# A change to a kernel

A Trainium2 kernel in raw Bass. Each change is traced through the code before it is run; then its result is given, and at the end why.

## The inputs

The reference program's inputs, by name, type and shape:

~~~text
x: float32 [6250, 128]
src: int32 [106250]
dst: int32 [106250]
edge_attr_128: float32 [106250, 128]
edge_weight: float32 [106250]
L0_gnn_W1: float32 [3, 128, 128]
L0_gnn_b1: float32 [3, 128]
L0_gnn_g1: float32 [3, 128]
L0_gnn_be1: float32 [3, 128]
L0_gnn_W2: float32 [3, 128, 128]
L0_gnn_b2: float32 [3, 128]
L0_gnn_gbn: float32 [2, 128]
L0_gnn_bbn: float32 [2, 128]
L1_gnn_W1: float32 [128, 128]
L1_gnn_b1: float32 [128]
L1_gnn_W2: float32 [128, 128]
L1_gnn_b2: float32 [128]
L2_gnn_W_l: float32 [128, 128]
L2_gnn_b_l: float32 [128]
L2_gnn_W_r: float32 [128, 128]
L2_gnn_gamma: float32 [128]
L2_gnn_beta: float32 [128]
L3_gnn_W_pool: float32 [128, 128]
L3_gnn_b_pool: float32 [128]
L3_gnn_W1_self: float32 [128, 128]
L3_gnn_W1_neigh: float32 [128, 128]
L3_gnn_b1: float32 [128]
L3_gnn_W2_self: float32 [128, 128]
L3_gnn_W2_neigh: float32 [128, 128]
L3_gnn_b2: float32 [128]
~~~

## The kernel

This version passes the check below. Parts that the changes do not touch are left out, as marked.

~~~python
import numpy as np
from contextlib import ExitStack
import concourse.bass as bass
from concourse import mybir
N = 6250
E = 106250
D = 128
GT = 8
G = 2 * -(-E // (2 * 128 * GT))
T = G * GT
EP = T * 128
GE = GT * 128
W = 128
NCOPY = 4
NR = N + 150
BLK = 625
NBLK = N // BLK
TN = 125
TPB = BLK // TN
YW = D + 1
BIG = 3.0e38
MAX_PASS = 4
BN_EPS = 1e-5
NORM_EPS = 1e-12
def build_program(nc, a, out):
    F32, I32, BF16 = mybir.dt.float32, mybir.dt.int32, mybir.dt.bfloat16
    ALU, ACT, AX = mybir.AluOpType, mybir.ActivationFunctionType, mybir.AxisListType
    ctx = ExitStack()
    with ctx:
        def sb(name, shape, dt=F32):
            return ctx.enter_context(nc.sbuf_tensor(name, shape, dt))
        def sem(name):
            return ctx.enter_context(nc.semaphore(name))
        table = nc.dram_tensor("table", [NR, D], F32).ap()
        ysum = [nc.dram_tensor(f"ysum{k}", [NR, YW], F32).ap() for k in range(NCOPY)]
        start_penalty = nc.dram_tensor("start_penalty", [G, GE], F32).ap()
        X = sb("X", [128, N])
        H = sb("H", [128, N + W])
        A = sb("A", [128, N + W])
        B = sb("B", [128, N])
        DEG = sb("DEG", [128, N + W])
        WS = H
        gbuf = [sb(f"gbuf{b}", [128, GT, D]) for b in range(2)]
        sel = [sb(f"sel{b}", [128, GT, W]) for b in range(2)]
        SS = [sb(f"SS{b}", [128, BLK]) for b in range(2)]
        ST = [sb(f"ST{b}", [128, TPB, D]) for b in range(2)]
        src_i = sb("src_i", [128, T + 2 * GT], I32)
# ... lines 48 to 55 left out
        ident = sb("ident", [128, 128])
# ... lines 57 to 65 left out
        cf = sb("cf", [128, 5])
# ... lines 67 to 70 left out
        wt = {n: weights[:, i, :] for i, n in enumerate(wnames)}
        vec = {n: vectors[:, i:i + 1] for i, n in enumerate(vnames)}
# ... lines 73 to 80 left out
        before = B[:, 0:GE].rearrange("p (k e) -> p k e", k=GT)
# ... lines 82 to 102 left out
        PS = ctx.enter_context(nc.psum_tensor("PS", [128, 4096], F32))
        blk_ps = [PS[:, 1024 * b:1024 * b + BLK] for b in range(2)]
        row_ps = [PS[:, 2048 + 1024 * b:2048 + 1024 * b + TPB * 128] for b in range(2)]
# ... lines 106 to 125 left out
        ysum_zeroed = sem("ysum_zeroed")
# ... lines 127 to 131 left out
        pass_clear = sem("pass_clear")
# ... lines 133 to 138 left out
        lin_src = sem("lin_src")
        lin_full = sem("lin_full")
        lin_taken = sem("lin_taken")
        aff_done = sem("aff_done")
# ... lines 143 to 146 left out
        ss_ready = sem("ss_ready")
        ss_kept = sem("ss_kept")
        rows_full = sem("rows_full")
        rows_staged = sem("rows_staged")
# ... lines 151 to 171 left out
        scattered = [sem(f"scattered{k}") for k in range(NCOPY)]
# ... lines 173 to 180 left out
        def cols(i, b):
            return bass.ds(i * (2 * BLK) + b * BLK, BLK)
        def tiles(i, b, ahead=0):
            return bass.ds(i * (2 * GT) + (b + ahead) * GT, GT)
        def bc(col, n):
            return col.to_broadcast([128, n])
        def rows_written(eng, n):
            for b in range(2):
                eng.wait_ge(rows_out[b], 16 * (NBLK // 2) * n)
# ... lines 190 to 206 left out
        def q_sel(q):
            return q * (G + 1) - (1 if q > MAX_PASS else 0)
        def gathered_value(q, i):
            return i * (16 * GT) + 16 * GT * (1 + q * (G // 2))
        def pe_sum(pe, q, extra=None):
# ... lines 212 to 226 left out
        def pe_max(pe, q):
            def weigh(i, b):
                pe.wait_ge(gathered[b], gathered_value(q, i))
                pe.wait_ge(diag_ready, i * 2 + (b + 1))
                pe.wait_ge(scanned, i * 2 + (b + 1))
                for k in range(GT):
                    last = nc.tensor.matmul(msg_ps[b][:, k * 128:(k + 1) * 128], gbuf[b][:, k, :],
                                            diag[:, k, :], start=True, stop=True)
                last.then_inc(msg_full, 1)
            def ends(i, b):
                pe.wait_ge(scanned, i * 2 + (b + 3))
                pe.wait_ge(rev_kept, i * 2 + (b + 1))
                for k in range(GT):
                    last = nc.tensor.transpose(rev_ps[:, k * 128:(k + 1) * 128],
                                               scan[b][:, k * 128:(k + 1) * 128], ident[:, :])
                last.then_inc(rev_full, 1)
                pe.wait_ge(rev_kept, i * 2 + (b + 2))
                pe.wait_ge(sel_ready, q_sel(q) + i * 2 + (b + 1))
                pe.wait_ge(placed, q * G + i * 2 + (b + 1))
                for k in range(GT):
                    last = nc.tensor.matmul(agg_ps[b], scan_rows[:, k, :], sel[b][:, k, :],
                                            start=(k == 0), stop=(k == GT - 1))
                last.then_inc(summed, 1)
            weigh(0, 0)
            with pe.Fori(0, G // 2 - 1) as i:
                weigh(i, 1)
                ends(i, 0)
                weigh(i + 1, 0)
                ends(i, 1)
            weigh(G // 2 - 1, 1)
            ends(G // 2 - 1, 0)
            ends(G // 2 - 1, 1)
            pe.wait_ge(placed, G * (q + 1) + 2)
        def act_max(act):
            def diagonals(i, b):
                act.wait_ge(msg_full, i * 2 + (b + 2))
                for k in range(GT):
                    last = nc.scalar.activation(diag[:, k, :], ident[:, :], ACT.Copy,
                                                scale=ew[:, bass.ds(i * (2 * GT) + (b * GT + k), 1)])
                last.then_inc(diag_ready, 1)
            def keep(i, b):
                act.wait_ge(rev_full, i * 2 + (b + 1))
                act.wait_ge(summed, MAX_PASS * G + i * 2 + (b + 2))
                nc.scalar.activation(scan_rows_flat, rev_ps, ACT.Copy).then_inc(rev_kept, 1)
            diagonals(0, 0)
            with act.Fori(0, G // 2 - 1) as i:
                diagonals(i, 1)
                keep(i, 0)
                diagonals(i + 1, 0)
                keep(i, 1)
            diagonals(G // 2 - 1, 1)
            keep(G // 2 - 1, 0)
            keep(G // 2 - 1, 1)
        def dve_max(dve, q, clears):
            fill_first(dve)
            dve_clear(dve)
            dve.wait_ge(pass_clear, clears)
            with dve.Fori(0, G // 2) as i:
                for b in range(2):
# ... lines 286 to 290 left out
                    nc.vector.tensor_tensor_scan(scan[b], pen[b], msg_ps[b], scan[1 - b][:, GE - 1:GE],
                                                 ALU.add, ALU.max).then_inc(scanned, 1)
                    fill_slots(dve, i, b, 2)
                    build_sel(dve, sel[b], at, is_end).then_inc(sel_ready, 1)
                    dve.wait_ge(summed, q * G + i * 2 + (b + 3))
                    dve.wait_ge(placed, q * G + i * 2 + (b + 2))
                    nc.vector.tensor_tensor(out=A[:, bass.ds(base, W)], in0=A[:, bass.ds(base, W)],
                                            in1=agg_ps[b], op=ALU.add).then_inc(placed, 1)
            dve.wait_ge(placed, 2 + G * (q + 1))
        def sp_max(sp):
            with sp.Fori(0, G // 2) as i:
                for b in range(2):
                    sp.wait_ge(scanned, i * 2 + (b + 1))
                    sp.dma_start(pen[b], start_penalty[bass.ds(i * 2 + b, 1), :].to_broadcast([128, GE])
                                 ).then_inc(pen_in[b], 16)
        def dve_clear(dve, extra=None):
            nc.vector.memset(A[:, :], 0.0).then_inc(pass_clear, 1)
            if extra is not None:
                nc.vector.memset(extra[:, :], 0.0).then_inc(pass_clear, 1)
        def fill_slots(dve, i, b, ahead):
            nc.vector.tensor_copy(idx_slot[b][:, :], src_i[:, tiles(i, b, ahead)]).then_inc(idx_ready, 1)
        def fill_first(dve):
            for b in range(2):
                nc.vector.tensor_copy(idx_slot[b][:, :], src_i[:, b * GT:(b + 1) * GT]).then_inc(idx_ready, 1)
        def build_sel(dve, where, at, scale=None):
            if scale is None:
                return nc.vector.tensor_tensor(
                    out=where[:, :, :], in0=iota[:, :].unsqueeze(1).to_broadcast([128, GT, W]),
                    in1=keyloc[:, at(0, GT)].unsqueeze(2).to_broadcast([128, GT, W]), op=ALU.is_equal)
            for k in range(GT):
                last = nc.vector.tensor_scalar(where[:, k, :], iota[:, :], keyloc[:, at(k, 1)],
                                               scale[:, at(k, 1)], ALU.is_equal, ALU.mult)
            return last
        def dve_sum(dve, q, extra=None, scale=None, extra_cols=None, clears=0):
            def one_group(i, b, ahead):
                g = b + ahead
                at = lambda k, n: bass.ds(i * (2 * GT) + (g * GT + k), n)
                if extra_cols is not None:
                    nc.vector.tensor_copy(col_slot[g % 2][:, :], extra_cols[:, at(0, GT)])
                build_sel(dve, sel[g % 2], at, scale).then_inc(sel_ready, 1)
            fill_first(dve)
            dve_clear(dve, extra)
            one_group(0, 0, 0)
            dve.wait_ge(pass_clear, clears)
            with dve.Fori(0, G // 2) as i:
                for b in range(2):
                    base = dve.value_load(base_i[0:1, bass.ds(i * 2 + b, 1)], min_val=0, max_val=N)
                    one_group(i, b, 1)
                    dve.wait_ge(summed, q * G + i * 2 + (b + 3))
                    fill_slots(dve, i, b, 2)
                    dve.wait_ge(placed, q * G + i * 2 + (b + 2))
                    last = nc.vector.tensor_tensor(out=A[:, bass.ds(base, W)], in0=A[:, bass.ds(base, W)],
                                                   in1=agg_ps[b], op=ALU.add)
                    if extra is not None:
                        last = nc.vector.tensor_tensor(out=extra[:, bass.ds(base, W)],
                                                       in0=extra[:, bass.ds(base, W)],
                                                       in1=extra_ps[b], op=ALU.add)
                    last.then_inc(placed, 1)
            dve.wait_ge(placed, 2 + G * (q + 1))
        def block_matmul(ps, left, src, i, b, start, stop):
            nc.tensor.matmul(ps[:, 0:512], left, src[:, bass.ds(i * (2 * BLK) + b * BLK, 512)],
                             start=start, stop=stop)
            return nc.tensor.matmul(ps[:, 512:BLK], left,
                                    src[:, bass.ds(i * (2 * BLK) + (b * BLK + 512), BLK - 512)],
                                    start=start, stop=stop)
        def pe_linear(pe, n, terms, after_src=None, free=None):
            with pe.Fori(0, NBLK // 2) as i:
                for b in range(2):
                    if after_src is not None:
                        pe.wait_ge(after_src[0], after_src[1] + i * 2 + (b + 1))
                    if free is not None:
                        pe.wait_ge(free[0], free[1])
                    pe.wait_ge(lin_taken, NBLK * n + i * 2 + (b + 1))
                    for j, (w, src) in enumerate(terms):
                        last = block_matmul(blk_ps[b], wt[w], src, i, b, j == 0, j == len(terms) - 1)
                    last.then_inc(lin_full, 1)
            pe.wait_ge(lin_taken, NBLK * (n + 1) + 2)
        def act_linear(act, n, func, bias, dst):
            with act.Fori(0, NBLK // 2) as i:
                for b in range(2):
                    act.wait_ge(lin_full, NBLK * n + i * 2 + (b + 1))
                    nc.scalar.activation(dst[:, cols(i, b)], blk_ps[b], func, bias=vec[bias]).then_inc(lin_taken, 1)
        def act_rows_of(act, r, src, after):
            with act.Fori(0, NBLK // 2) as i:
                for b in range(2):
                    act.wait_ge(after[0], after[1] + i * 2 + (b + 1))
                    act.wait_ge(rows_full, NBLK * r + i * 2 + (b + 1))
                    nc.scalar.activation(SS[b][:, :], src[:, cols(i, b)], ACT.Copy).then_inc(ss_ready, 1)
                    act_row(act, r, i, b)
        def act_affine(act, m, src, dst=None, ss=None):
            act.wait_ge(bn_coef, m + 1)
            def both(i):
                for b in range(2):
                    if ss is not None:
                        act.wait_ge(rows_full, NBLK * ss + i * 2 + (b + 1))
                        act.wait_ge(ss_kept, NBLK * ss + i * 2 + (b + 1))
                    ins = nc.scalar.activation(dst[:, cols(i, b)] if ss is None else SS[b][:, :],
                                               src[:, cols(i, b)], ACT.Relu, bias=cf[:, 4:5], scale=cf[:, 3:4])
                    if ss is None:
                        ins.then_inc(aff_done, 1)
                    else:
                        ins.then_inc(ss_ready, 1)
                        act_row(act, ss, i, b)
            first = 1 if ss == 0 else 0
            if first:
                both(0)
            with act.Fori(first, NBLK // 2) as i:
                both(i)
        def dve_stats(dve, n, s, src):
            with dve.Fori(0, NBLK // 2) as i:
                for b in range(2):
                    dve.wait_ge(lin_taken, NBLK * n + i * 2 + (b + 3))
                    for h, (lo, w) in enumerate(((0, 313), (313, 312))):
                        nc.vector.bn_stats(stats[:, bass.ds(i * 4 + (2 * b + h), 1), :].rearrange("p a s -> p (a s)"),
                                           src[:, bass.ds(i * (2 * BLK) + (b * BLK + lo), w)]
                                           ).then_inc(stats_done, 1)
        def dve_batchnorm(dve, m, gamma, beta):
            dve.wait_ge(stats_done, 2 * NBLK * (m + 1))
            nc.vector.bn_aggr(mv[:, :], stats[:, :, :].rearrange("p a s -> p (a s)")).then_inc(bn_var, 1)
            dve.wait_ge(bn_sd, m + 1)
            link(dve, nc.vector.reciprocal(cf[:, 1:2], cf[:, 0:1]))
            link(dve, nc.vector.tensor_tensor(out=cf[:, 3:4], in0=cf[:, 1:2], in1=vec[gamma], op=ALU.mult))
            link(dve, nc.vector.tensor_tensor(out=cf[:, 2:3], in0=cf[:, 3:4], in1=mv[:, 0:1], op=ALU.mult))
            nc.vector.tensor_tensor(out=cf[:, 4:5], in0=vec[beta], in1=cf[:, 2:3],
                                    op=ALU.subtract).then_inc(bn_coef, 1)
        def act_batchnorm(act, m):
            act.wait_ge(bn_var, m + 1)
            nc.scalar.activation(cf[:, 0:1], mv[:, 1:2], ACT.Sqrt, bias=eps_bn[:, :]).then_inc(bn_sd, 1)
        def pe_rows(pe, r):
            with pe.Fori(0, NBLK // 2) as i:
                for b in range(2):
                    pe.wait_ge(ss_ready, NBLK * r + i * 2 + (b + 1))
                    pe.wait_ge(rows_staged, NBLK * r + i * 2 + (b + 1))
                    for j in range(TPB):
                        last = nc.tensor.transpose(row_ps[b][0:TN, j * 128:(j + 1) * 128],
                                                   SS[b][:, j * TN:(j + 1) * TN], ident[:, :])
                    last.then_inc(rows_full, 1)
            pe.wait_ge(rows_staged, NBLK * (r + 1) + 2)
        def act_row(act, r, i, b):
            act.wait_ge(rows_full, NBLK * r + i * 2 + (b + 3))
            if r or not isinstance(i, int):
                act.wait_ge(rows_out[b], 16 * (NBLK // 2) * r + i * 16)
            nc.scalar.activation(ST[b][0:TN, :, :], row_ps[b][0:TN, :].rearrange("p (j f) -> p j f", j=TPB),
                                 ACT.Copy).then_inc(rows_staged, 1)
        def sp_rows(sp, r, where):
            with sp.Fori(0, NBLK // 2) as i:
                for b in range(2):
                    sp.wait_ge(rows_staged, NBLK * r + i * 2 + (b + 3))
                    sp.dma_start(where[cols(i, b), :].rearrange("(j p) f -> p j f", p=TN),
                                 ST[b][0:TN, :, :]).then_inc(rows_out[b], 16)
        def dve_center(dve, n, term, after=None):
            with dve.Fori(0, NBLK // 2) as i:
                for b in range(2):
                    if after is not None:
                        dve.wait_ge(after[0], after[1] + i * 2 + (b + 1))
                    nc.vector.tensor_tensor(out=X[:, cols(i, b)], in0=X[:, cols(i, b)],
                                            in1=term[:, cols(i, b)], op=ALU.add).then_inc(added, 1)
            with dve.Fori(0, NBLK // 2) as i:
                for b in range(2):
                    dve.wait_ge(mean_full, NBLK * n + i * 2 + (b + 1))
                    nc.vector.tensor_tensor(out=X[:, cols(i, b)], in0=X[:, cols(i, b)],
                                            in1=blk_ps[b], op=ALU.subtract).then_inc(centered, 1)
        def pe_center(pe, n):
            with pe.Fori(0, NBLK // 2) as i:
                for b in range(2):
                    pe.wait_ge(added, NBLK * n + i * 2 + (b + 1))
                    pe.wait_ge(centered, NBLK * n + i * 2 + (b + 1))
                    block_matmul(blk_ps[b], mean_m[:, :], X, i, b, True, True).then_inc(mean_full, 1)
            pe.wait_ge(centered, NBLK * (n + 1) + 2)
        def act_norm(act, n, src, sq, eps, after, keep=None, rows=None):
            with act.Fori(0, NBLK // 2) as i:
                for b in range(2):
                    act.wait_ge(after[0], after[1] + i * 2 + (b + 1))
                    nc.scalar.activation(sq[:, cols(i, b)], src[:, cols(i, b)], ACT.Square).then_inc(sq_ready, 1)
            with act.Fori(0, NBLK // 2) as i:
                for b in range(2):
                    act.wait_ge(norm_full, NBLK * n + i * 2 + (b + 1))
                    nc.scalar.activation(sq[:, cols(i, b)], blk_ps[b], ACT.Sqrt, bias=eps).then_inc(sd_ready, 1)
            if rows is not None:
                with act.Fori(0, NBLK // 2) as i:
                    for b in range(2):
                        act.wait_ge(ss_ready, NBLK * rows + i * 2 + (b + 1))
                        if keep is not None:
                            nc.scalar.activation(keep[:, cols(i, b)], SS[b][:, :], ACT.Copy).then_inc(ss_kept, 1)
                        act_row(act, rows, i, b)
        def pe_norm(pe, n, sq, left):
            with pe.Fori(0, NBLK // 2) as i:
                for b in range(2):
                    pe.wait_ge(sq_ready, NBLK * n + i * 2 + (b + 1))
                    pe.wait_ge(sd_ready, NBLK * n + i * 2 + (b + 1))
                    block_matmul(blk_ps[b], left[:, :], sq, i, b, True, True).then_inc(norm_full, 1)
            pe.wait_ge(sd_ready, NBLK * (n + 1) + 2)
        def dve_norm(dve, n, src, sq, floor=None, relu=False, dst=None, rows=None, kept=None):
            with dve.Fori(0, NBLK // 2) as i:
                for b in range(2):
# ... lines 486 to 495 left out
                    if rows is not None:
                        dve.wait_ge(rows_full, NBLK * rows + i * 2 + (b + 1))
                        if kept is not None:
                            dve.wait_ge(ss_kept, kept + i * 2 + (b + 1))
                    to = SS[b][:, :] if rows is not None else dst[:, cols(i, b)]
                    if relu:
                        ins = nc.vector.scalar_tensor_tensor(out=to, in0=src[:, cols(i, b)], scalar=0.0, in1=r,
                                                             op0=ALU.max, op1=ALU.mult)
                    else:
                        ins = nc.vector.tensor_tensor(out=to, in0=src[:, cols(i, b)], in1=r, op=ALU.mult)
                    ins.then_inc(ss_ready if rows is not None else scaled, 1)
            if rows is not None:
                dve.wait_ge(ss_ready, NBLK * (rows + 1))
        def dve_times(dve, dst, other, op, tell, after=None):
            with dve.Fori(0, NBLK // 2) as i:
                for b in range(2):
                    if after is not None:
                        dve.wait_ge(after[0], after[1] + i * 2 + (b + 1))
                    nc.vector.tensor_tensor(out=dst[:, cols(i, b)], in0=dst[:, cols(i, b)],
                                            in1=other[:, cols(i, b)], op=op).then_inc(tell, 1)
        def dve_keep(dve, r):
            with dve.Fori(0, NBLK // 2) as i:
                for b in range(2):
                    dve.wait_ge(ss_ready, NBLK * r + i * 2 + (b + 1))
                    nc.vector.tensor_copy(H[:, cols(i, b)], SS[b][:, :]).then_inc(ss_kept, 1)
        chained = [0]
        def link(dve, ins):
            chained[0] += 1
            ins.then_inc(dve_chain, 1)
            dve.wait_ge(dve_chain, chained[0])
        def dve_scatter(dve):
# ... lines 527 to 558 left out
        def pe_scatter(pe):
            def key_rows(b):
                for k in range(GT):
                    last = nc.tensor.matmul(keyrow_ps[:, k * 128:(k + 1) * 128], bc(col_slot[b][:, k:k + 1], 128),
                                            ident[:, :], start=True, stop=True)
                last.then_inc(kr_full, 1)
# ... lines 565 to 567 left out
            with pe.Fori(0, G // 2) as i:
                for b in range(2):
# ... lines 570 to 581 left out
                    for k in range(GT):
                        last = nc.tensor.matmul(v_ps[:, k, 0:YW], mcount[:, k, :], xwin[b], start=True, stop=True)
                    last.then_inc(v_full, 1)
            pe.wait_ge(v_kept, G + 1)
        def act_scatter(act):
            PER_COPY = 16 * GT // NCOPY
            def one_group(i, b):
                act.wait_ge(m_full, i * 2 + (b + 3))
                act.wait_ge(v_full, i * 2 + (b + 2))
                nc.scalar.activation(mcount, m_ps.rearrange("p (k e) -> p k e", k=GT), ACT.Copy).then_inc(m_kept, 1)
                act.wait_ge(v_full, i * 2 + (b + 3))
                if not isinstance(i, int):
                    for c in range(NCOPY):
                        act.wait_ge(scattered[c], i * (2 * PER_COPY) + PER_COPY * (b - 1))
                nc.scalar.activation(summed_rows[b], v_ps[:, :, 0:YW], ACT.Copy).then_inc(v_kept, 1)
            for b in range(2):
                one_group(0, b)
            with act.Fori(1, G // 2) as i:
                for b in range(2):
                    one_group(i, b)
        def pool_scatter(pool):
            added_to = [pool.alloc_register(f"added_to{c}") for c in range(NCOPY)]
            for c in range(NCOPY):
                pool.reg_mov(added_to[c], 16)
            def one_group(i, b):
                pool.wait_ge(row_idx, i * 2 + (b + 1))
                pool.wait_ge(v_kept, i * 2 + (b + 2))
                for k in range(GT):
                    c = k % NCOPY
                    if k >= NCOPY or b or not isinstance(i, int):
                        pool.wait_ge(scattered[c], pool.snap(added_to[c], min_val=16, max_val=16 * T))
                        pool.reg_add(added_to[c], added_to[c], 16)
                    nc.gpsimd.indirect_dma_start(
                        out=ysum[c], out_offset=bass.IndirectOffsetOnAxis(ap=idx_slot[b][:, k:k + 1], axis=0),
                        in_=summed_rows[b][:, k, :], in_offset=None, compute_op=ALU.add,
                    ).then_inc(scattered[c], 16)
            for b in range(2):
                one_group(0, b)
# ... lines 620 to 622 left out
        def sp_scatter(sp):
            with sp.Fori(0, G // 2) as i:
                for b in range(2):
                    base = sp.value_load(base_i[0:1, bass.ds(i * 2 + b, 1)], min_val=0, max_val=N)
                    sp.wait_ge(v_full, i * 2 + (b + 1))
                    sp.dma_start(xwin[b][:, 0:D], table[bass.ds(base, W), :]).then_inc(xwin_in[b], 16)
        def sp_readback(sp):
            sp.wait_ge(v_kept, G + 1)
            for c in range(NCOPY):
                sp.wait_ge(scattered[c], 16 * T // NCOPY)
            with sp.Fori(0, NBLK // 2) as i:
                for b in range(2):
                    sp.wait_ge(parts_used, i * 2 + (b + 1))
                    for k in range(NCOPY):
                        sp.dma_start(parts[b][:, k * TPB * YW:(k + 1) * TPB * YW].rearrange("p (j f) -> p j f", j=TPB),
                                     ysum[k][cols(i, b), :].rearrange("(j p) f -> p j f", p=TN)
                                     ).then_inc(parts_in[b], 16)
# ... lines 640 to 656 left out
        def pe_readback(pe):
            with pe.Fori(0, NBLK // 2) as i:
                for b in range(2):
                    pe.wait_ge(y_chain, i * 6 + (3 * b + 3))
                    pe.wait_ge(yT_kept, i * 2 + (b + 1))
                    for j in range(TPB):
                        last = nc.tensor.transpose(PS[:, 1024 * b + 128 * j:1024 * b + 128 * j + TN],
                                                   yrow[b][0:TN, j, :], ident[0:TN, 0:TN])
                    last.then_inc(yT_full, 1)
            pe.wait_ge(yT_kept, NBLK + 2)
        def act_readback(act):
            with act.Fori(0, NBLK // 2) as i:
                for b in range(2):
                    act.wait_ge(yT_full, i * 2 + (b + 3))
                    nc.scalar.activation(A[:, cols(i, b)].rearrange("p (j n) -> p j n", j=TPB),
                                         PS[:, 1024 * b:1024 * b + 128 * TPB].rearrange("p (j n) -> p j n", j=TPB)
                                         [:, :, 0:TN], ACT.Copy).then_inc(yT_kept, 1)
        def pool_general(pool, n, source):
            slots = pool.alloc_register(f"general_slots{n}")
            pool.reg_mov(slots, 3 * T * n + 3)
            with pool.Fori(0, T // 2) as i:
                for b in range(2):
                    pool.wait_ge(general_slots, pool.snap(slots, min_val=3, max_val=21 * T))
                    pool.reg_add(slots, slots, 3)
                    nc.gpsimd.indirect_dma_start(
                        out=gbuf[b][:, 0, :], out_offset=None, in_=source,
                        in_offset=bass.IndirectOffsetOnAxis(ap=idx_slot[b][:, 0:1], axis=0),
                    ).then_inc(gathered[b], 16)
        def pe_general(pe, n):
            with pe.Fori(0, T // 2) as i:
                for b in range(2):
                    pe.wait_ge(gathered[b], 16 * (T // 2) * n + i * 16 + 16)
                    nc.tensor.matmul(agg_ps[b], gbuf[b][:, 0, :], sel[b][:, 0, :], start=True, stop=True)
                    nc.tensor.matmul(extra_ps[b], bc(col_slot[b][:, 0:1], 128), ident[:, :],
                                     start=True, stop=True).then_inc(general_full, 1)
            pe.wait_ge(general_used, T * (n + 1))
        def dve_general(dve, n, keys, index, scale=None, extra=None, extra_cols=None, maximum=False):
            nc.vector.memset(A[:, :], -BIG if maximum else 0.0)
            if extra is not None:
                nc.vector.memset(extra[:, :], 0.0)
            dve.drain()
            with dve.Fori(0, T // 2) as i:
                for b in range(2):
                    t = bass.ds(i * 2 + b, 1)
                    nc.vector.tensor_copy(idx_slot[b][:, 0:1], index[:, t]).then_inc(general_slots, 1)
                    nc.vector.tensor_scalar(sel[b][:, 0, :], ident[:, :], ones[:, 0:1] if scale is None
                                            else scale[:, t], None, ALU.mult).then_inc(general_slots, 1)
                    nc.vector.tensor_copy(col_slot[b][:, 0:1], ones[:, 0:1] if extra_cols is None
                                          else extra_cols[:, t]).then_inc(general_slots, 1)
                    dve.wait_ge(general_full, T * n + i * 2 + (b + 1))
                    nc.vector.tensor_copy(tick[:, 3:4], tick[:, 2:3])
                    with dve.Fori(0, 128) as e:
                        key = dve.value_load(keys[0:1, bass.ds(i * 256 + e + b * 128, 1)], min_val=0, max_val=N)
                        col = bass.ds(key, 1)
                        nc.vector.tensor_tensor(out=A[:, col], in0=A[:, col], in1=agg_ps[b][:, bass.ds(e, 1)],
                                                op=ALU.max if maximum else ALU.add)
                        if extra is not None:
                            nc.vector.tensor_tensor(out=extra[:, col], in0=extra[:, col],
                                                    in1=extra_ps[b][:, bass.ds(e, 1)], op=ALU.add)
                        dve.drain()
                    dve.sem_inc(general_used, 1)
            if maximum:
                nc.vector.scalar_tensor_tensor(out=A[:, :], in0=A[:, :], scalar=-0.9 * BIG, in1=A[:, :],
                                               op0=ALU.is_gt, op1=ALU.mult)
                dve.drain()
        def either(eng, usual, general):
            with eng.If(flag[eng] == 0):
                usual()
            with eng.Else():
                general()
        def load_flag(eng):
            eng.wait_ge(flag_ready, 1)
            flag[eng] = eng.snap(eng.value_load(flag_i[0:1, 0:1], min_val=0, max_val=1))
        flag = {}
        @block.sync
        def _(sp):
            for dst, src in ((src_i[:, :], a["src_t"]), (ew[:, :], a["ew_t"]), (X[:, :], a["x_t"]), (weights[:, :, :], a["weights"]),
                             (vectors[:, :], a["vectors"]), (dst_i, a["dst_t"]), (next_i, a["dst_next_t"]),
                             (row_i, a["dst_rows"]), (prev_i, a["dst_prev_rows"]),
                             (key_i, a["src_key_t"])):
                sp.dma_start(dst, src).then_inc(loaded, 16)
            sp.wait_ge(setup_done, 1)
            sp.dma_start(start_penalty, row_pen).then_inc(pen_out, 16)
            sp.dma_start(table[N:NR, :].rearrange("(p r) f -> p (r f)", p=75), H[0:75, 0:2 * D]).then_inc(pen_out, 16)
            for k in range(NCOPY):
                zeroed = ysum[k].rearrange("a b -> (a b)").rearrange("(p c) -> p c", p=128)
                for c in range(5):
                    w = NR * YW // (128 * 5)
                    sp.dma_start(zeroed[:, c * w:(c + 1) * w], H[:, 0:w]).then_inc(ysum_zeroed, 16)
            sp.wait_ge(pen_out, 32)
            sp.wait_ge(ysum_zeroed, 16 * 5 * NCOPY)
            load_flag(sp)
            sp_rows(sp, 0, table)
            sp_rows(sp, 1, table)
            sp_rows(sp, 2, table)
            rows_written(sp, 3)
            with sp.If(flag[sp] == 0):
                sp_scatter(sp)
                sp_readback(sp)
            sp_rows(sp, 3, table)
            sp_rows(sp, 4, table)
            sp_rows(sp, 5, table)
            with sp.If(flag[sp] == 0):
                sp_max(sp)
            sp_rows(sp, 6, table)
            sp_rows(sp, 7, out)
            rows_written(sp, 8)
        @block.gpsimd
        def _(pool):
            nc.gpsimd.memset(ident[:, :], 1.0).then_inc(const_ready, 1)
            nc.gpsimd.memset(earlier[:, :], 1.0).then_inc(const_ready, 1)
            nc.gpsimd.iota(iota[:, :], pattern=[[1, W]], base=0, channel_multiplier=0,
                           allow_small_or_imprecise_dtypes=True).then_inc(const_ready, 1)
            nc.gpsimd.iota(trash[:, :], pattern=[[0, 1]], base=NR - 128, channel_multiplier=1,
                           allow_small_or_imprecise_dtypes=True).then_inc(const_ready, 1)
            pool.wait_ge(const_ready, 4)
            nc.gpsimd.affine_select(out=ident[:, :], in_=ident[:, :], compare_op=ALU.is_equal, fill=0.0, base=0,
                                    pattern=[[-1, 128]], channel_multiplier=1).then_inc(const_ready, 1)
            nc.gpsimd.affine_select(out=earlier[:, :], in_=earlier[:, :], compare_op=ALU.is_gt, fill=0.0, base=0,
                                    pattern=[[-1, 128]], channel_multiplier=1).then_inc(const_ready, 1)
            load_flag(pool)
            either(pool, lambda: pool_gather(pool, 0, a["x"]), lambda: pool_general(pool, 0, a["x"]))
            for q in (1, 2):
                rows_written(pool, q)
                either(pool, lambda: pool_gather(pool, q, table), lambda: pool_general(pool, q, table))
            rows_written(pool, 3)
            pool.wait_ge(ysum_zeroed, 16 * 5 * NCOPY)
            either(pool, lambda: pool_scatter(pool), lambda: pool_general(pool, 3, table))
            for q, r in ((3, 4), (4, 6), (5, 7)):
                rows_written(pool, r)
                either(pool, lambda: pool_gather(pool, q, table), lambda: pool_general(pool, q + 1, table))
        @block.scalar
        def _(act):
            act.wait_ge(pen_out, 32)
            act.wait_ge(ysum_zeroed, 16 * 5 * NCOPY)
            load_flag(act)
            for m in range(3):
                act_linear(act, 2 * m, ACT.Identity, f"L0_b1_{m}", dst=B)
                act_batchnorm(act, 2 * m)
                act_affine(act, 2 * m, B, dst=A)
                act_linear(act, 2 * m + 1, ACT.Identity, f"L0_b2_{m}", dst=B)
                if m < 2:
                    act_batchnorm(act, 2 * m + 1)
                    act_affine(act, 2 * m + 1, B, ss=m)
            act_norm(act, 0, B, A, zero_c[:, :], (lin_taken, 5 * NBLK + 2))
            act_norm(act, 1, X, A, eps_bn[:, :], (centered, 2), keep=X, rows=2)
            with act.If(flag[act] == 0):
                act_scatter(act)
                act_readback(act)
            act_linear(act, 6, ACT.Relu, "L1_b1", dst=B)
            act_linear(act, 7, ACT.Identity, "L1_b2", dst=A)
            act_norm(act, 2, X, B, eps_bn[:, :], (centered, NBLK + 2), keep=X, rows=3)
            act_linear(act, 8, ACT.Identity, "L2_b_l", dst=B)
            act_batchnorm(act, 5)
            act_affine(act, 5, B, dst=A)
            act_norm(act, 3, X, B, eps_bn[:, :], (centered, 2 * NBLK + 2), keep=X, rows=4)
            act_linear(act, 9, ACT.Relu, "L3_b_pool", dst=B)
            act_rows_of(act, 5, B, (lin_taken, 9 * NBLK + 2))
            with act.If(flag[act] == 0):
                act_max(act)
            act_linear(act, 10, ACT.Identity, "L3_b1", dst=B)
            act_norm(act, 4, B, A, zero_c[:, :], (lin_taken, 10 * NBLK + 2), keep=B, rows=6)
            act_linear(act, 11, ACT.Relu, "L3_b2", dst=A)
            act_norm(act, 5, X, B, eps_bn[:, :], (centered, 3 * NBLK + 2), rows=7)
        @block.vector
        def _(dve):
# ... lines 823 to 870 left out
            clears = 0
            for m in range(3):
                if m:
                    dve_keep(dve, m - 1)
                extra = DEG if m == 0 else None
                clears += 2 if m == 0 else 1
                either(dve, lambda: dve_sum(dve, m, extra=extra, clears=clears),
                       lambda: dve_general(dve, m, a["dst_flat"], src_i, extra=extra))
                if m == 0:
                    link(dve, nc.vector.tensor_scalar(DEG[:, :], DEG[:, :], 1.0, None, ALU.max))
                    link(dve, nc.vector.reciprocal(DEG[:, :], DEG[:, :]))
                dve_times(dve, A, X if m == 0 else H, ALU.add, lin_src)
                dve_stats(dve, 2 * m, 2 * m, B)
                dve_batchnorm(dve, 2 * m, f"L0_g1_{m}", f"L0_be1_{m}")
                if m < 2:
                    dve_stats(dve, 2 * m + 1, 2 * m + 1, B)
                    dve_batchnorm(dve, 2 * m + 1, f"L0_gbn_{m}", f"L0_bbn_{m}")
            dve_norm(dve, 0, B, A, floor=NORM_EPS, dst=B)
# ... lines 889 to 928 left out
        def _(pe):
            pe.wait_ge(const_ready, 6)
            pe.wait_ge(loaded, 16 * 10)
            pe.wait_ge(lohi_done, 1)
            nc.tensor.transpose(PS[0:G, 0:128], least, ident[:, :])
            nc.tensor.transpose(PS[0:G, 128:256], most, ident[:, :]).then_inc(lohi_ps, 1)
            pe.wait_ge(lohi_done, 2)
            nc.tensor.matmul(PS[:, 512:512 + G], lohi[0:G, 0:1].to_broadcast([G, 128]), ident[0:G, 0:G],
                             start=True, stop=True).then_inc(base_ps, 1)
            pe.wait_ge(lohi_done, 3)
            nc.tensor.matmul(PS[0:1, 1024:1025], lohi[0:G, 3:4], ones[0:G, 0:1],
                             start=True, stop=True).then_inc(flag_ps, 1)
            load_flag(pe)
            for m in range(3):
                either(pe, lambda: pe_sum(pe, m, extra="degree" if m == 0 else None), lambda: pe_general(pe, m))
                pe_linear(pe, 2 * m, [(f"L0_W1_{m}", A)], after_src=(lin_src, m * NBLK))
                pe_linear(pe, 2 * m + 1, [(f"L0_W2_{m}", A)], after_src=(aff_done, m * NBLK))
                if m < 2:
                    pe_rows(pe, m)
            pe_norm(pe, 0, A, ones)
            pe_center(pe, 0)
            pe_norm(pe, 1, A, mean_m)
            pe_rows(pe, 2)
            with pe.If(flag[pe] == 0):
                pe_scatter(pe)
                pe_readback(pe)
            with pe.Else():
                pe_general(pe, 3)
            pe_linear(pe, 6, [("L1_W1", A)], after_src=(yT_kept, 2))
            pe_linear(pe, 7, [("L1_W2", B)], after_src=(lin_taken, 6 * NBLK + 2))
            pe_center(pe, 1)
            pe_norm(pe, 2, B, mean_m)
            pe_rows(pe, 3)
            either(pe, lambda: pe_sum(pe, 3, extra="weight"), lambda: pe_general(pe, 4))
            pe_linear(pe, 8, [("L2_W_l", A), ("L2_W_r", X)], after_src=(lin_src, 3 * NBLK))
            pe_center(pe, 2)
            pe_norm(pe, 3, B, mean_m)
            pe_rows(pe, 4)
            pe_linear(pe, 9, [("L3_W_pool", X)], after_src=(ss_kept, 4 * NBLK + 2))
            pe_rows(pe, 5)
            either(pe, lambda: pe_max(pe, MAX_PASS), lambda: pe_general(pe, 5))
            pe_linear(pe, 10, [("L3_W1_self", X), ("L3_W1_neigh", A)], after_src=(lin_src, 5 * NBLK))
            pe_norm(pe, 4, A, ones)
            pe_rows(pe, 6)
            either(pe, lambda: pe_sum(pe, 5), lambda: pe_general(pe, 6))
            pe_linear(pe, 11, [("L3_W2_self", B), ("L3_W2_neigh", A)], after_src=(lin_src, 6 * NBLK))
            pe_center(pe, 3)
            pe_norm(pe, 5, B, mean_m)
            pe_rows(pe, 7)
WEIGHTS = {
# ... lines 979 to 986 left out
VECTORS = {
# ... lines 988 to 993 left out
def kernel(**inputs):
    import concourse.bacc as bacc
    from concourse.bass_utils import run_bass_kernel_spmd
    def edges(x, tiles, pad):
        flat = np.full(tiles * 128, pad, x.dtype)
        flat[:x.size] = x
        return np.ascontiguousarray(flat.reshape(tiles, 128).T)
    x, dst = np.asarray(inputs["x"]), np.asarray(inputs["dst"])
# ... lines 1002 to 1022 left out
    handles = {n: nc.dram_tensor(f"in_{n}", v.shape, mybir.dt.from_np(v.dtype), kind="ExternalInput").ap()
               for n, v in arrays.items()}
    out = nc.dram_tensor("out", (N, D), mybir.dt.float32, kind="ExternalOutput").ap()
# ... lines 1026 to 1028 left out
~~~

## The check

Each version is built for the chip and then run in the instruction-level simulator with its race detector on. The run must end, and the outputs must be finite and agree with the reference within bounds. A version can fail by a data race, a semaphore race, a deadlock, NaN or inf, wrong values, a read of memory that it has not written, or a refusal by the build. The simulator fills memory that was never written with NaN and refuses most reads of bytes that still belong to an earlier tile.

## Change 1, to the kernel above

~~~diff
--- before.py
+++ after.py
@@ -303,8 +303,13 @@
                     sp.wait_ge(scanned, i * 2 + (b + 1))
                     sp.dma_start(pen[b], start_penalty[bass.ds(i * 2 + b, 1), :].to_broadcast([128, GE])
                                  ).then_inc(pen_in[b], 16)
-        def dve_clear(dve, extra=None):
-            nc.vector.memset(A[:, :], 0.0).then_inc(pass_clear, 1)
+        def dve_clear(dve, extra=None, start=None):
+            if start is None:
+                nc.vector.memset(A[:, :], 0.0).then_inc(pass_clear, 1)
+            else:
+                if start is not A:
+                    nc.vector.tensor_copy(A[:, 0:N], start[:, 0:N])
+                nc.vector.memset(A[:, N:N + W], 0.0).then_inc(pass_clear, 1)
             if extra is not None:
                 nc.vector.memset(extra[:, :], 0.0).then_inc(pass_clear, 1)
         def fill_slots(dve, i, b, ahead):
@@ -321,7 +326,7 @@
                 last = nc.vector.tensor_scalar(where[:, k, :], iota[:, :], keyloc[:, at(k, 1)],
                                                scale[:, at(k, 1)], ALU.is_equal, ALU.mult)
             return last
-        def dve_sum(dve, q, extra=None, scale=None, extra_cols=None, clears=0):
+        def dve_sum(dve, q, extra=None, scale=None, extra_cols=None, clears=0, start=None):
             def one_group(i, b, ahead):
                 g = b + ahead
                 at = lambda k, n: bass.ds(i * (2 * GT) + (g * GT + k), n)
@@ -329,7 +334,7 @@
                     nc.vector.tensor_copy(col_slot[g % 2][:, :], extra_cols[:, at(0, GT)])
                 build_sel(dve, sel[g % 2], at, scale).then_inc(sel_ready, 1)
             fill_first(dve)
-            dve_clear(dve, extra)
+            dve_clear(dve, extra, start)
             one_group(0, 0, 0)
             dve.wait_ge(pass_clear, clears)
             with dve.Fori(0, G // 2) as i:
@@ -370,32 +375,49 @@
                 for b in range(2):
                     act.wait_ge(lin_full, NBLK * n + i * 2 + (b + 1))
                     nc.scalar.activation(dst[:, cols(i, b)], blk_ps[b], func, bias=vec[bias]).then_inc(lin_taken, 1)
-        def act_rows_of(act, r, src, after):
-            with act.Fori(0, NBLK // 2) as i:
-                for b in range(2):
-                    act.wait_ge(after[0], after[1] + i * 2 + (b + 1))
-                    act.wait_ge(rows_full, NBLK * r + i * 2 + (b + 1))
-                    nc.scalar.activation(SS[b][:, :], src[:, cols(i, b)], ACT.Copy).then_inc(ss_ready, 1)
-                    act_row(act, r, i, b)
+        def in_pairs(eng, block_of, row_of):
+            block_of(0, 0)
+            block_of(0, 1)
+            row_of(0, 0)
+            block_of(1, 0)
+            row_of(0, 1)
+            with eng.Fori(1, NBLK // 2 - 1) as i:
+                block_of(i, 1)
+                row_of(i, 0)
+                block_of(i + 1, 0)
+                row_of(i, 1)
+            block_of(NBLK // 2 - 1, 1)
+            row_of(NBLK // 2 - 1, 0)
+            row_of(NBLK // 2 - 1, 1)
+        def act_linear_rows(act, n, r, func, bias):
+            def block_of(i, b):
+                act.wait_ge(lin_full, NBLK * n + i * 2 + (b + 1))
+                act.wait_ge(rows_full, NBLK * r + i * 2 + (b + 1))
+                nc.scalar.activation(SS[b][:, :], blk_ps[b], func, bias=vec[bias]).then_inc(ss_ready, 1)
+            in_pairs(act, block_of, lambda i, b: act_row(act, r, i, b))
+            act.sem_inc(lin_taken, NBLK)
+        def pe_linear_rows(pe, n, r, w, src):
+            def block_of(i, b):
+                pe.wait_ge(ss_ready, NBLK * r - 1 + i * 2 + b)
+                block_matmul(blk_ps[b], wt[w], src, i, b, True, True).then_inc(lin_full, 1)
+            def row_of(i, b):
+                pe_row(pe, r, i, b)
+            in_pairs(pe, block_of, row_of)
+            pe.wait_ge(rows_staged, NBLK * (r + 1) + 2)
         def act_affine(act, m, src, dst=None, ss=None):
             act.wait_ge(bn_coef, m + 1)
-            def both(i):
-                for b in range(2):
-                    if ss is not None:
-                        act.wait_ge(rows_full, NBLK * ss + i * 2 + (b + 1))
-                        act.wait_ge(ss_kept, NBLK * ss + i * 2 + (b + 1))
-                    ins = nc.scalar.activation(dst[:, cols(i, b)] if ss is None else SS[b][:, :],
-                                               src[:, cols(i, b)], ACT.Relu, bias=cf[:, 4:5], scale=cf[:, 3:4])
-                    if ss is None:
-                        ins.then_inc(aff_done, 1)
-                    else:
-                        ins.then_inc(ss_ready, 1)
-                        act_row(act, ss, i, b)
-            first = 1 if ss == 0 else 0
-            if first:
-                both(0)
-            with act.Fori(first, NBLK // 2) as i:
-                both(i)
+            if ss is None:
+                with act.Fori(0, NBLK // 2) as i:
+                    for b in range(2):
+                        nc.scalar.activation(dst[:, cols(i, b)], src[:, cols(i, b)], ACT.Relu, bias=cf[:, 4:5],
+                                             scale=cf[:, 3:4]).then_inc(aff_done, 1)
+                return
+            def block_of(i, b):
+                act.wait_ge(rows_full, NBLK * ss + i * 2 + (b + 1))
+                act.wait_ge(ss_kept, NBLK * ss + i * 2 + (b + 1))
+                nc.scalar.activation(SS[b][:, :], src[:, cols(i, b)], ACT.Relu, bias=cf[:, 4:5],
+                                     scale=cf[:, 3:4]).then_inc(ss_ready, 1)
+            in_pairs(act, block_of, lambda i, b: act_row(act, ss, i, b))
         def dve_stats(dve, n, s, src):
             with dve.Fori(0, NBLK // 2) as i:
                 for b in range(2):
@@ -416,19 +438,21 @@
         def act_batchnorm(act, m):
             act.wait_ge(bn_var, m + 1)
             nc.scalar.activation(cf[:, 0:1], mv[:, 1:2], ACT.Sqrt, bias=eps_bn[:, :]).then_inc(bn_sd, 1)
+        def pe_row(pe, r, i, b):
+            pe.wait_ge(ss_ready, NBLK * r + i * 2 + (b + 1))
+            pe.wait_ge(rows_staged, NBLK * r + i * 2 + (b + 1))
+            for j in range(TPB):
+                last = nc.tensor.transpose(row_ps[b][0:TN, j * 128:(j + 1) * 128],
+                                           SS[b][:, j * TN:(j + 1) * TN], ident[:, :])
+            last.then_inc(rows_full, 1)
         def pe_rows(pe, r):
             with pe.Fori(0, NBLK // 2) as i:
                 for b in range(2):
-                    pe.wait_ge(ss_ready, NBLK * r + i * 2 + (b + 1))
-                    pe.wait_ge(rows_staged, NBLK * r + i * 2 + (b + 1))
-                    for j in range(TPB):
-                        last = nc.tensor.transpose(row_ps[b][0:TN, j * 128:(j + 1) * 128],
-                                                   SS[b][:, j * TN:(j + 1) * TN], ident[:, :])
-                    last.then_inc(rows_full, 1)
+                    pe_row(pe, r, i, b)
             pe.wait_ge(rows_staged, NBLK * (r + 1) + 2)
         def act_row(act, r, i, b):
             act.wait_ge(rows_full, NBLK * r + i * 2 + (b + 3))
-            if r or not isinstance(i, int):
+            if r or not isinstance(i, int) or i:
                 act.wait_ge(rows_out[b], 16 * (NBLK // 2) * r + i * 16)
             nc.scalar.activation(ST[b][0:TN, :, :], row_ps[b][0:TN, :].rearrange("p (j f) -> p j f", j=TPB),
                                  ACT.Copy).then_inc(rows_staged, 1)
@@ -517,7 +541,8 @@
             with dve.Fori(0, NBLK // 2) as i:
                 for b in range(2):
                     dve.wait_ge(ss_ready, NBLK * r + i * 2 + (b + 1))
-                    nc.vector.tensor_copy(H[:, cols(i, b)], SS[b][:, :]).then_inc(ss_kept, 1)
+                    nc.vector.tensor_copy(A[:, cols(i, b)], SS[b][:, :]).then_inc(ss_kept, 1)
+            dve.wait_ge(ss_kept, NBLK * (r + 1) + 2)
         chained = [0]
         def link(dve, ins):
             chained[0] += 1
@@ -604,12 +629,14 @@
             for c in range(NCOPY):
                 pool.reg_mov(added_to[c], 16)
             def one_group(i, b):
+                first = pool.snap(added_to[0], min_val=16, max_val=16 * T)
                 pool.wait_ge(row_idx, i * 2 + (b + 1))
                 pool.wait_ge(v_kept, i * 2 + (b + 2))
                 for k in range(GT):
                     c = k % NCOPY
                     if k >= NCOPY or b or not isinstance(i, int):
-                        pool.wait_ge(scattered[c], pool.snap(added_to[c], min_val=16, max_val=16 * T))
+                        pool.wait_ge(scattered[c], pool.snap(added_to[c], min_val=16, max_val=16 * T)
+                                     if k else first)
                         pool.reg_add(added_to[c], added_to[c], 16)
                     nc.gpsimd.indirect_dma_start(
                         out=ysum[c], out_offset=bass.IndirectOffsetOnAxis(ap=idx_slot[b][:, k:k + 1], axis=0),
@@ -690,8 +717,12 @@
                     nc.tensor.matmul(extra_ps[b], bc(col_slot[b][:, 0:1], 128), ident[:, :],
                                      start=True, stop=True).then_inc(general_full, 1)
             pe.wait_ge(general_used, T * (n + 1))
-        def dve_general(dve, n, keys, index, scale=None, extra=None, extra_cols=None, maximum=False):
-            nc.vector.memset(A[:, :], -BIG if maximum else 0.0)
+        def dve_general(dve, n, keys, index, scale=None, extra=None, extra_cols=None, maximum=False,
+                        start=None):
+            nc.vector.memset(A[:, N if start is A else 0:N + W], -BIG if maximum else 0.0)
+            if start is not None and start is not A:
+                dve.drain()
+                nc.vector.tensor_copy(A[:, 0:N], start[:, 0:N])
             if extra is not None:
                 nc.vector.memset(extra[:, :], 0.0)
             dve.drain()
@@ -788,7 +819,6 @@
         @block.scalar
         def _(act):
             act.wait_ge(pen_out, 32)
-            act.wait_ge(ysum_zeroed, 16 * 5 * NCOPY)
             load_flag(act)
             for m in range(3):
                 act_linear(act, 2 * m, ACT.Identity, f"L0_b1_{m}", dst=B)
@@ -810,8 +840,7 @@
             act_batchnorm(act, 5)
             act_affine(act, 5, B, dst=A)
             act_norm(act, 3, X, B, eps_bn[:, :], (centered, 2 * NBLK + 2), keep=X, rows=4)
-            act_linear(act, 9, ACT.Relu, "L3_b_pool", dst=B)
-            act_rows_of(act, 5, B, (lin_taken, 9 * NBLK + 2))
+            act_linear_rows(act, 9, 5, ACT.Relu, "L3_b_pool")
             with act.If(flag[act] == 0):
                 act_max(act)
             act_linear(act, 10, ACT.Identity, "L3_b1", dst=B)
@@ -874,12 +903,13 @@
                     dve_keep(dve, m - 1)
                 extra = DEG if m == 0 else None
                 clears += 2 if m == 0 else 1
-                either(dve, lambda: dve_sum(dve, m, extra=extra, clears=clears),
-                       lambda: dve_general(dve, m, a["dst_flat"], src_i, extra=extra))
+                h = A if m else X
+                either(dve, lambda: dve_sum(dve, m, extra=extra, clears=clears, start=h),
+                       lambda: dve_general(dve, m, a["dst_flat"], src_i, extra=extra, start=h))
                 if m == 0:
                     link(dve, nc.vector.tensor_scalar(DEG[:, :], DEG[:, :], 1.0, None, ALU.max))
                     link(dve, nc.vector.reciprocal(DEG[:, :], DEG[:, :]))
-                dve_times(dve, A, X if m == 0 else H, ALU.add, lin_src)
+                dve.sem_inc(lin_src, NBLK)
                 dve_stats(dve, 2 * m, 2 * m, B)
                 dve_batchnorm(dve, 2 * m, f"L0_g1_{m}", f"L0_be1_{m}")
                 if m < 2:
@@ -964,8 +994,8 @@
             pe_center(pe, 2)
             pe_norm(pe, 3, B, mean_m)
             pe_rows(pe, 4)
-            pe_linear(pe, 9, [("L3_W_pool", X)], after_src=(ss_kept, 4 * NBLK + 2))
-            pe_rows(pe, 5)
+            pe.wait_ge(ss_kept, 5 * NBLK + 2)
+            pe_linear_rows(pe, 9, 5, "L3_W_pool", X)
             either(pe, lambda: pe_max(pe, MAX_PASS), lambda: pe_general(pe, 5))
             pe_linear(pe, 10, [("L3_W1_self", X), ("L3_W1_neigh", A)], after_src=(lin_src, 5 * NBLK))
             pe_norm(pe, 4, A, ones)
~~~

### Trace

1. Diff by hunk.
- `dve_clear`/`dve_sum` gain `start`: A[:, 0:N] is copied or kept, and the tail A[:, N:N+W] is zeroed; `pass_clear`.
- `act_rows_of` goes; `in_pairs`, `act_linear_rows` and `pe_linear_rows` arrive: SS, blk_ps (banks 0-3), row_ps (banks 4-7), `lin_full`, `ss_ready`, `lin_taken`.
- `act_affine` with `ss` uses `in_pairs`.
- `pe_row` is split out; the `act_row` guard gains `or i`.
- `dve_keep` writes A instead of H and ends with a wait.
- `pool_scatter` takes `first` early.
- `dve_general` gains `start`.
- ACT loses its `ysum_zeroed` wait.
- Linear 9 and rows 5 merge on ACT and PE.
- The layer loop passes `start=h` and replaces `dve_times` with `dve.sem_inc(lin_src, NBLK)`.

2. Does the uncounted `tensor_copy(A, X)` at m=0 finish before A is read? The tail memset and the DEG memset follow it on DVE and each increments `pass_clear`; `dve.wait_ge(pass_clear, clears)` with clears=2 precedes the loop. The Trainium skill (PSUM page) says the VectorE queue is strict FIFO, and its VectorE page says the next op starts after the pipe empties, with a semaphore needed for visibility. The later memsets' increments together with the wait give that. Counts are 2, 1, 1 over m, matching 2, 3, 4. The copy and the tail memset touch disjoint columns. X comes from a load; the DVE setup is left out, but `fill_first` reads `src_i` from the same batch of loads just before.

3. For m=1 and 2, `start is A`. `dve_keep` fills all ten blocks of A and then waits `ss_kept >= NBLK*(r+1)+2`. The base is 2: `act_affine` lets block 0 pass at 1 and block 2 at 3. So r=0 ends at 12, r=1 at 22, exactly the waited values. Is A free when `dve_keep` writes? Linear 2m+1 of the previous layer read it. PE's `lin_full` leads to ACT's `lin_taken`, then to `dve_stats`, whose last wait is NBLK*n+12. DVE has passed that, so PE's reads and ACT's affine writes of A are ordered before.

4. `dve.sem_inc(lin_src, NBLK)` is no engine-attached increment; can it run ahead of the adds? `dve_sum` ends with `dve.wait_ge(placed, 2 + G * (q + 1))`; the general branch drains after each column. The m=0 links also wait. So A is complete. Values of `lin_src` are 10, 20, 30, as with ten single increments; PE waits m*10+1 to m*10+10. Arithmetic: A = h + sum, what `dve_times` produced. The general branch with X does memset, drain, copy, drain; with A it clears only the tail.

5. ACT order under `in_pairs` (NBLK//2 = 5, loop i=1,2,3): blocks 0,1, row 0, block 2, row 1; then i=1: block 3, row 2, block 4, row 3; i=3: block 7, row 6, block 8, row 7; end: block 9, row 8, row 9. Every index occurs once.
Affine with ss=0: block 2 overwrites SS[0] after `rows_full >= 3` (base 2, so row 0 transposed) and `ss_kept >= 3` (block 0 kept). DVE needs only `ss_ready >= 1` to keep block 0, and PE row 0 the same. No cycle. With ss=1, block 0 waits `rows_full >= 11`: rows 0 to 8 of the first pass, including the last reader of SS[0].

6. The guard in `act_row`: r=0, i=0 skips; dynamic i=1 waits 16; Python integer i=4 waits 64 through `or i`. Four stores from ST[b] are then done. For r=5, row 0 waits 400, all five earlier passes on that half.

7. Linear 9, r=5, on PE: block 0 waits `ss_ready >= 49`, block 1 50, row 0 51, block 2 51, row 1 52, block 3 52, last block 9 waits 58. Block k needs blocks up to k-2 taken, and ACT increments `ss_ready` on the very activation that reads blk_ps. So the reuse of banks 0-1 or 2-3 is ordered; at k=2, ss_ready 51 means block 0 was read. Blocks 0 and 1 start after `pe_norm`'s `sd_ready` wait, so the former readers are gone.
Do PE and ACT meet in a bank? While ACT reads block 1 (banks 2-3), PE writes block 2 (banks 0-1). Row k waits `rows_staged >= 50+k+1` with base 2, that is row k-2 staged, so banks 4-5 and 6-7 alternate safely.

8. Can this pairing lock? ACT row 0 needs `rows_full` 53, made by PE row 0, which needs ss_ready 51 from ACT block 0. PE row 2 needs ss_ready 53 (ACT block 2) and rows_staged 53 (ACT row 0). ACT block 2 needs lin_full 93 (PE block 2) and rows_full 53. ACT block 3 needs lin_full 94, whose PE block 3 needs ss_ready 52. At the end, PE row 9 needs ss_ready 60 and rows_staged 60 (row 7). All progress.

9. X for linear 9: ACT's `keep=X` copies for rows 2, 3, 4 bring `ss_kept` to 52; `pe.wait_ge(ss_kept, 5 * NBLK + 2)` is 52, so the whole X is ready.

10. `act.sem_inc(lin_taken, NBLK)` may fire while the last ST copy is in flight. What does it release? PE's linear 10 waits `lin_taken >= 101`; the sum is 92+10=102. All blk_ps reads are complete, since ACT's last row waited rows_full 62, which needed ss_ready 60. Row_ps is guarded by PE's final wait `rows_staged >= 62`, before `pe_max` touches PSUM. `act_norm(4)` bases at 102 and stays consistent.

11. B is no longer written by linear 9. Its later use in the max pass lies partly in omitted lines; removing a writer and reader adds no access, and `lin_taken` still reaches 102 for any waiter.

12. The removed ACT wait on `ysum_zeroed`: it kept the zeroing DMA's read of H ahead of `dve_keep`'s write to H, and that write is gone. Later writers of H (WS) come after the layer loop; ACT rows at r=0 wait `rows_out`, produced by SP stores issued after SP's own `ysum_zeroed` wait, so the order passes to DVE through `ss_ready`. Pool keeps its own wait. The `pen_out` wait stays.

13. `first` in `pool_scatter`: copy 0's register changes only after k=0's wait in the group, so the early snap is the same value; k=4 snaps anew. In group (0,0) it is unused. The loop around it is partly left out, but the helper is printed.

14. Legality: the new ACT activation reads PSUM in two banks (625 columns), as `act_linear` does, and writes SBUF; the Trainium skill says trn2 allows multi-bank reads. Matmuls stay in one bank each (512 and 113 columns). No allocation grows.

15. Weighing: the riskiest new access is PE's overwrite of blk_ps in `pe_linear_rows`, closed by `pe.wait_ge(ss_ready, NBLK * r - 1 + i * 2 + b)`; next is A's reuse by `dve_keep`, closed by the `lin_taken` waits in `dve_stats`. No fault was found in the printed lines; residual risk is in the omitted DVE lines. The forecast is that the version passes.

Verdict before the run: it passes the check (chance of passing: 88 in 100).

### Result

The version passed the check.

## Why change 1 passed

A near version failed with a data race:

~~~text
RaceCondition: Single-core race (core 0)
WRITE(ST0) without proper synchronization with prior op READ(ST0) that updates rows_out0 to 64, but this WRITE only waited on rows_out0 >= 48. The prior op is SDMA packets on HWDGE queue of SP (qSPDynamicHW) engines 0,1,2,3,4 (#38 on engine 0).
Prior Instruction I-113 :  SP DMACopy out=[dt.float32@table_set:R[SP_tmp_111][[128, 125], [16000, 5], [1, 128]], R64[SP_bcreg1_lo:SP_bcreg1_hi]] in=[dt.float32@ST0_set:[[640, 125], [128, 5], [1, 128]], R64[SP_bcreg1_lo:SP_bcreg1_hi]] queue=qSPDynamicHW mode=Copy oob_is_err=True cce_op=AluOpType.bypass single_packet=False ant_dge_precooked=True  update:S[rows_out0]+=16
[cut]
~~~

From that version to this one (the hunks that bear on the fault; 5 others are left out):

~~~diff
--- before.py
+++ after.py
@@ -452,5 +453,5 @@
         def act_row(act, r, i, b):
             act.wait_ge(rows_full, NBLK * r + i * 2 + (b + 3))
-            if r or not isinstance(i, int):
+            if r or not isinstance(i, int) or i:
                 act.wait_ge(rows_out[b], 16 * (NBLK // 2) * r + i * 16)
             nc.scalar.activation(ST[b][0:TN, :, :], row_ps[b][0:TN, :].rearrange("p (j f) -> p j f", j=TPB),
~~~

The weakest place is the reuse of the two staging buffers once `in_pairs` peels blocks at both ends. For r=0 the old `act_affine` ran only pair 0 with a Python index, so the old guard `if r or not isinstance(i, int):` skipped `rows_out` only while ST0 and ST1 were still fresh. `in_pairs` also calls `row_of(NBLK // 2 - 1, b)` with the Python integer 4.

The near version kept the old guard, so at r=0 rows 8 and 9 skipped the wait. The message fits row 8. The last wait on `rows_out0` was 16*3 = 48, made by row 6 in the loop trip i=3. SP's store of row 6 reads ST0 and raises the semaphore to 64, and row 8 overwrote ST0 without waiting for it. `rows_full` orders only PE's transposes, not that DMA.

With `or i`, i=4 waits for 64, which is four completed stores from that buffer. Pair 0 still skips the wait safely. The rule comes from the message and the DMA skill page: on a DMA's own semaphore, only the full count shows it complete.

Two other new orders also hold in the printed lines: `dve_keep` ends on `ss_kept` 12 and 22, and `pe_linear_rows` block 2 waits for `ss_ready` 51, the increment of ACT's read of block 0.

On a chip. No chip run of this version is shown, and a pass in the simulator leaves that open.

The trace in hindsight. Step 6 decided it: it ran the integer index 4 through `or i` and found the wait of 64, the very value the near run lacked. Steps 3, 5, 7, 8, 9 and 10 recount correctly (12 and 22; rows 0 to 8; 49 to 58; 53; 52; 102). Step 15 ranked the PSUM overwrite as riskiest and left out the ST reuse it had already closed. Steps 2 and 11, and in step 12 the claim that later H writers come after the layer loop, lean on left-out DVE lines; the pass settles those doubts for the simulator only. The `dve_general` branch is not shown to have run.

To carry over. When a loop is peeled at its end as well as its start, check every guard that tests for a Python integer index as a sign of the first trip: the last trip is now an integer too, and must still wait for the DMA that reads the buffer it reuses.
